# A change to a kernel

A Trainium2 kernel in Tile. Each change is traced through the code before it is run; then its result is given, and at the end why.

## The inputs

From the reference program:

~~~python
kernel_name = 'mk_decoder_postln_d1_seqx_r2_0d2d95'
~~~

The reference program's inputs, by name, type and shape:

~~~text
x: float32 [8, 512, 512]
ctx_1024: float32 [8, 512, 512]
mask_BxS2_bf1: bool [8, 512]
L0_attn_ln_w: float32 [512]
L0_attn_ln_b: float32 [512]
L0_attn_in_proj_w: float32 [512, 2048]
L0_attn_conv_w: float32 [1024, 4]
L0_attn_conv_b: float32 [1024]
L0_attn_x_proj_w: float32 [1024, 64]
L0_attn_dt_proj_w: float32 [32, 1024]
L0_attn_dt_proj_b: float32 [1024]
L0_attn_A_log: float32 [1024, 16]
L0_attn_D_param: float32 [1024]
L0_attn_out_proj_w: float32 [1024, 512]
L0_attn_res_scale: float32 [1]
L0_xattn_Wq: float32 [512, 512]
L0_xattn_bq: float32 [512]
L0_xattn_Wk: float32 [512, 512]
L0_xattn_bk: float32 [512]
L0_xattn_Wv: float32 [512, 512]
L0_xattn_bv: float32 [512]
L0_xattn_Wo: float32 [512, 512]
L0_xattn_bo: float32 [512]
L0_ffn_wg: float32 [32, 512]
L0_ffn_w1: float32 [32, 512, 512]
L0_ffn_w2: float32 [32, 512, 512]
L0_ffn_w3: float32 [32, 512, 512]
L0_ffn_sw1: float32 [512, 512]
L0_ffn_sw2: float32 [512, 512]
L0_ffn_sw3: float32 [512, 512]
~~~

## The kernel

This version passes the check below. Parts that the changes do not touch are left out, as marked.

~~~python
# ... lines 1 to 5 stand in the diff
from concourse.masks import make_identity
F32 = mybir.dt.float32
I32 = mybir.dt.int32
U8 = mybir.dt.uint8
AF = mybir.ActivationFunctionType
ALU = mybir.AluOpType
AX = mybir.AxisListType
PSUM = bass.MemoryType.PSUM
DRAM = bass.MemoryType.DRAM
P = 128
B, S, D = 8, 512, 512
DC = D // P
EPS = 1e-5
LN_EXP = "natural_log_exp_and_others"
DI = 1024
NST = 16
RANK = 32
CC = DI // P
T = 256
NT_ = T // P
NG = NST // 4
NQ = 4
QP = P // NQ
NB = 4
NPB = 3
NH = 16
HD = 32
SC = S // P
E = 32
K = 4
G = 8
EG = E // G
LG = 4
N = B * S
CAP = int(1.25 * N * K / E)
# ... lines 41 to 46 stand in the diff
    mv = pool.tile([P, n, 2], F32, tag=f"{name}mv")
    for j, t in enumerate(tiles):
        st = pool.tile([P, 6], F32, tag=f"{name}st")
        nc.vector.bn_stats(st, t)
        nc.vector.bn_aggr(mv[:, j, :], st)
    v = pool.tile([P, n], F32, tag=f"{name}v")
    nc.vector.tensor_scalar(v, mv[:, :, 1], EPS, None, ALU.add)
    def roots():
        r = pool.tile([P, n], F32, tag=f"{name}r")
        nc.scalar.activation(r, v, AF.Ln)
        nc.scalar.activation(r, r, AF.Exp, scale=-0.5)
        def scaled():
            m = pool.tile([P, n], F32, tag=f"{name}m")
            nc.vector.tensor_tensor(m, v, r, ALU.mult)
            nc.vector.tensor_tensor(m, m, r, ALU.mult)
            nc.vector.tensor_scalar(m, m, -0.5, 1.5, ALU.mult, ALU.add)
            nc.vector.tensor_tensor(r, r, m, ALU.mult)
            less = pool.tile([P, n], F32, tag=f"{name}less")
            nc.vector.scalar_tensor_tensor(less, mv[:, :, 0], -1.0, r, ALU.mult, ALU.mult)
            for j, (t, o) in enumerate(zip(tiles, outs)):
                nc.scalar.activation(o, t, AF.Identity, bias=less[:, j : j + 1], scale=r[:, j : j + 1])
            if then:
# ... lines 69 to 75 stand in the diff
    cp = ctx.enter_context(tc.tile_pool(name="l_const", bufs=1))
    sm = ctx.enter_context(tc.tile_pool(name="l_small", bufs=2))
    gm = ctx.enter_context(tc.tile_pool(name="l_gate", bufs=1))
    p1 = ctx.enter_context(tc.tile_pool(name="l_p1", bufs=1))
    p2 = ctx.enter_context(tc.tile_pool(name="l_p2", bufs=2))
    p3 = ctx.enter_context(tc.tile_pool(name="l_p3", bufs=2))
    dp = ctx.enter_context(tc.tile_pool(name="l_dram", bufs=2, space=DRAM))
    psm = ctx.enter_context(tc.tile_pool(name="l_psm", bufs=2, space=PSUM))
    psy = ctx.enter_context(tc.tile_pool(name="l_psy", bufs=1, space=PSUM))
    pss = ctx.enter_context(tc.tile_pool(name="l_pss", bufs=2, space=PSUM))
    pso = ctx.enter_context(tc.tile_pool(name="l_pso", bufs=1, space=PSUM))
    ident = cp.tile([P, P], F32, name="l_ident")
    make_identity(nc, ident)
    def const(name, shape, src):
        t = cp.tile(shape, F32, name=f"l_{name}")
        nc.sync.dma_start(t, src)
        return t
    def rows(w):
        return w.rearrange("(c p) f -> p c f", p=P)
    def pieces():
        w_in, w_out = rows(a["in_proj_w"]), rows(a["out_proj_w"])
        xs = [w_in[:, :, 2 * q * P : 2 * (q + 1) * P] for q in range(CC // 2)]
        zs = [w_in[:, :, DI + 2 * q * P : DI + 2 * (q + 1) * P] for q in range(CC // 2)]
        outs = [w_out[:, 2 * q : 2 * q + 2, :] for q in range(CC // 2)]
        n = B * (S // T)
        order = list(xs)
        for i in range(n):
            order += (outs if i else []) + zs + (xs if i + 1 < n else [])
        order += outs
        got = []
        for n, src in enumerate(order + [None]):
            nxt = None
            if src is not None:
                nxt = mp.tile([P, 4 * 2 * P], F32, tag="wm", name="wm", bufs=3).rearrange(
                    "p (c f) -> p c f", c=src.shape[1]
                )
                nc.sync.dma_start(nxt, src)
            got.append(nxt)
            for _ in range((0, 0, 2, 1)[min(n, 3)]):
                yield got.pop(0)
    def begun(it):
        first = next(it)
        return chain([first], it)
    x0 = mp.tile([P, NT_, D], F32, tag="xt", name="xt")
    nc.sync.dma_start(x0, a["x"][0, 0:T, :].rearrange("(j p) d -> p j d", p=P))
    piece = begun(pieces())
    lnw = const("lnw", [P, DC], a["ln_w"])
    lnb = const("lnb", [P, DC], a["ln_b"])
# ... lines 124 to 130 left out
    bq = cp.tile([P, DC], F32, name="l_bq")
    bk = cp.tile([P, DC], F32, name="l_bk")
    bv = cp.tile([P, DC], F32, name="l_bv")
    bo = cp.tile([P, D], F32, name="l_bo")
    wg = cp.tile([P, DC, E], F32, name="l_wg")
# ... lines 136 to 151 left out
    before = cp.tile([P, P], F32, name="l_before")
    nc.gpsimd.affine_select(
        out=before, in_=ones, pattern=[[1, P]], compare_op=ALU.is_gt, fill=0.0, base=0, channel_multiplier=-1
    )
    lower = cp.tile([P, G, G], F32, name="l_lower")
    nc.gpsimd.affine_select(
# ... lines 158 to 160 left out
        compare_op=ALU.is_gt,
# ... lines 162 to 165 left out
    masked = cp.tile([P, SC, E + K], F32, name="l_masked")
    nc.gpsimd.memset(masked[:, :, E:], -2.0)
    tops = cp.tile([P, SC, 8], F32, name="l_tops")
    first = cp.tile([P, E], F32, name="l_first")
    nc.gpsimd.iota(first, pattern=[[CAP, E]], base=-SLOTS, channel_multiplier=0, allow_small_or_imprecise_dtypes=True)
    first = first.unsqueeze(1).to_broadcast([P, SC, E])
    taken = cp.tile([P, SC + 1, E], F32, name="l_taken")
    nc.gpsimd.memset(taken, 0.0)
    qas, kas = [], []
    for i in range(NPB):
        qas.append(cp.tile([P, S], F32, name=f"l_qa{i}"))
        kas.append(cp.tile([P, S], F32, name=f"l_ka{i}"))
# ... lines 178 to 182 left out
    def big(tag, name):
        return p1.tile([P, SC * (ROW if tag == "s1" else D)], F32, tag=tag, name=name)
    def quad(tag, name):
        return big(tag, name)[:, 0 : DC * S].rearrange("p (c t) -> p c t", c=DC)
    zero = big("s3", "zero")[:, 0:ROW]
    nc.gpsimd.memset(zero, 0.0)
    nc.gpsimd.iota(zero.bitcast(I32)[:, D + E :], pattern=[[0, 1]], base=N, channel_multiplier=1)
    nc.sync.dma_start(based[N : N + P, :], zero[:, 0:D])
    def clear(e):
        nc.sync.dma_start(
            xbuf[e * CAP : (e + 1) * CAP, :].rearrange("(j p) d -> p j d", p=P),
            zero.unsqueeze(1).to_broadcast([P, CJ, ROW]),
        )
    def later_constants():
# ... lines 197 to 200 left out
        for i in range(NPB):
            for r0 in (HD + 1, 2 * HD + HD + 1):
                nc.sync.dma_start(
                    kas[i][r0 : r0 + 1, :].rearrange("p (c t) -> p c t", c=DC),
                    ones[0:1, :].unsqueeze(1).to_broadcast([1, DC, P]),
# ... lines 206 to 211 left out
    left, clock = [], []
    def wait(part):
        return (clock[0] + 3 if clock else 0), part
    def behind(part):
        return (clock[0] + 3 - (clock[0] + 2) % 3 if clock else 0), part
    def settle(force=False):
        due, later = [], []
        for x in left:
            (due if force or not clock or x[0] <= clock[0] else later).append(x)
        for _, part in due:
            rest = part()
            if rest:
                later.append(rest if isinstance(rest, tuple) else (0, rest))
# ... lines 225 to 232 left out
    def norm_x(f):
        xt = f["xt"]
        xs = [xt[:, j, :] for j in range(NT_)]
        return layernorm(nc, sm, xs, xs, "ln1", wait)
    def flip_x(q, f):
        if q == 0:
            f["xnT"], f["xs"] = mp.tile([P, DC, T], F32, tag="xnT", name="xnT"), {}
        xn, xnT = f["xt"], f["xnT"]
        ps = psm.tile([P, 2, T], F32, tag="mm", name="ps_t")
# ... lines 242 to 252 left out
    def project(f, name):
        w = next(piece)
        ps = psm.tile([P, 2, T], F32, tag="mm", name=name)
        for i in range(2):
            for dc in range(DC):
                nc.tensor.matmul(
# ... lines 259 to 262 left out
                    stop=(dc == DC - 1),
                )
        return ps
    def convolve(t, q, f):
        c0 = 2 * q
        ps = project(f, "ps_x")
        def first_tap():
# ... lines 270 to 277 left out
            f["xs"][q] = xs = mp.tile([P, 2, T], F32, tag="xs", name="xs", bufs=5)
            for i in range(2):
                c = c0 + i
                nc.scalar.activation(
                    xs[:, i, :], xp[:, i, 0:T], AF.Identity, bias=cb[:, c : c + 1], scale=cw[:, c, 0:1]
                )
            def other_taps():
                for i in range(2):
                    acc = xs[:, i, :]
# ... lines 287 to 292 left out
    def gate_x(q, f):
        if q == 0:
            f["zs"] = mp.tile([P, CC, T], F32, tag="zs", name="zs")
        ps = project(f, "ps_z")
        return lambda: nc.scalar.copy(f["zs"][:, 2 * q : 2 * q + 2, :], ps) and None
# ... lines 298 to 301 left out
    def x_proj(f):
        psd = psm.tile([P, 2, T], F32, tag="mm", name="ps_d")
        for c in range(CC):
            nc.tensor.matmul(
                psd[0:64, 0, :], w_x[:, c, :], f["xs"][c // 2][:, c % 2, :], start=(c == 0), stop=(c == CC - 1)
# ... lines 307 to 313 left out
    def bcast(f, g):
        got = []
        for r0 in (g, NST + g):
# ... lines 317 to 319 left out
            got.append(t.unsqueeze(1).to_broadcast([P, NB, T]))
        f["bc", g] = got
    def repeat(f, q, what, jj):
        f["rep", what, q, jj] = to = mp.tile([P, 2, 2, T], F32, tag="rep", name="rep", bufs=5)
        for j in range(2):
            r0 = (2 * jj + j) * QP
            src = f["ready", q][what][r0 : r0 + QP].rearrange("c i t -> c (i t)")
            nc.sync.dma_start(
                to[:, j].rearrange("p i t -> p (i t)"), src.unsqueeze(1).to_broadcast([QP, NQ, 2 * T])
            )
    def prepare(q, f):
        ps = psm.tile([P, 2, T], F32, tag="mm", name="ps_dt")
# ... lines 332 to 336 left out
        def exponentials():
# ... lines 338 to 348 left out
            def both():
# ... lines 350 to 352 left out
                nc.vector.tensor_tensor(dtx, dt, f["xs"][q], ALU.mult)
                f["ready", q] = dt, dtx
                return wait(timesD)
            def timesD():
                for i in range(2):
                    c = 2 * q + i
                    nc.scalar.activation(
                        f["xs"][q][:, i, :], f["xs"][q][:, i, :], AF.Identity, scale=dpar[:, c : c + 1]
                    )
            return wait(both)
# ... lines 363 to 370 left out
    def carry(t, q, g, jj):
        last = state[:, q, g, jj].unsqueeze(2)
        h = mp.tile([P, NB, T + 1], F32, tag="h", name="h", bufs=6)
# ... lines 374 to 383 left out
    def keep(t, q, g, jj, h):
        if t < S // T - 1:
            nc.scalar.copy(state[:, q, g, jj].unsqueeze(2), h[:, :, T : T + 1])
    def collect(f, q, g, jj, h):
# ... lines 388 to 391 left out
        hs, xs = (f.pop("half"), h), f["xs"][q]
        def products():
            if g == 0:
                f["py"] = psy.tile([P, 2, T], F32, tag="py", name="py")
                nc.tensor.matmul(f["py"], ident, xs, start=True, stop=False)
            for j in range(NQ):
                nc.tensor.matmul(
                    f["py"][j * QP : (j + 1) * QP, :, :],
                    fold,
                    hs[j // 2][:, 2 * (j % 2) : 2 * (j % 2) + 2, 0:T],
                    start=False,
                    stop=g == NG - 1,
                )
        return products
    def gated(q, f):
        f["xs"].pop(q)
        pair = f["zs"][:, 2 * q : 2 * q + 2, :]
        nc.vector.tensor_tensor(pair, pair, f["py"], ALU.mult)
# ... lines 410 to 413 left out
    def back(half, b, t, f):
        if half == 0:
            f["po"] = [psm.tile([P, D], F32, tag="mm", name="po") for j in range(NT_)]
        yg, o, pos = f["zs"], f["o"], f["po"]
        for q in range(half * CC // 4, (half + 1) * CC // 4):
            w = next(piece)
# ... lines 420 to 427 left out
        def norm():
# ... lines 429 to 432 left out
            to = x1d[r0 : r0 + T, :].rearrange("(j p) d -> p j d", p=P)
            return layernorm(nc, sm, outs, outs, "ln2", wait, lambda: nc.sync.dma_start(to, o))
        return wait(norm)
    loaded = {}
    def load(name):
        loaded[name] = w = p2.tile([P, DC, D], F32, tag="wa", name="wa")
# ... lines 439 to 443 left out
    def pick(b, x2t, x2T, st):
        pl = psm.tile([P, SC, E], F32, tag="mm", name="ps_l")
        for j in range(SC):
            for dc in range(DC):
                nc.tensor.matmul(
                    pl[:, j, :], x2T[:, dc, j * P : (j + 1) * P], wg[:, dc, :], start=(dc == 0), stop=(dc == DC - 1)
                )
        return wait(lambda: choose(b, x2t, pl, st))
    def choose(b, x2t, pl, st):
        m1 = new([1], "g_m1")
        nc.vector.tensor_reduce(m1, pl, AX.X, ALU.max)
        sc = new([E], "g_sc")
        nc.vector.tensor_tensor(sc, pl, wide(m1, [E]), ALU.subtract)
# ... lines 457 to 459 left out
        nc.vector.tensor_tensor(sc, sc, wide(m1, [E]), ALU.mult)
# ... lines 461 to 466 left out
        both = p3.tile([P, D], F32, tag="row", name="g_eq").rearrange("p (n j g h) -> p n j g h", n=2, j=SC, g=G)
        eq, gt = both[:, 0], both[:, 1]
        nc.vector.tensor_tensor(eq, other, own, ALU.is_equal)
        nc.vector.tensor_tensor(eq, eq, lower.unsqueeze(1).to_broadcast(square), ALU.mult)
        nc.vector.tensor_tensor(gt, other, own, ALU.is_gt)
        nc.vector.tensor_tensor(gt, gt, eq, ALU.add)
        nc.vector.tensor_reduce(rank.unsqueeze(3), gt, AX.X, ALU.add)
        nc.vector.tensor_scalar(rank, rank, float(LG), None, ALU.is_lt)
        kept = rank.unsqueeze(3).to_broadcast([P, SC, G, EG])
        w4 = masked[:, :, 0:E].rearrange("p j (g e) -> p j g e", g=G)
        nc.vector.tensor_tensor(w4, sc.rearrange("p j (g e) -> p j g e", g=G), kept, ALU.mult)
        nc.vector.tensor_scalar(rank, rank, -1.0, None, ALU.add)
        nc.vector.tensor_tensor(w4, w4, kept, ALU.add)
        return wait(lambda: best(b, x2t, sc, st)) if b < B - 1 else best(b, x2t, sc, st)
    def best(b, x2t, sc, st):
        for j in range(SC):
            nc.vector.max(tops[:, j, :], masked[:, j, 0:E])
        ws = new([1], "g_ws")
        nc.vector.tensor_reduce(ws, tops[:, :, 0:K], AX.X, ALU.add)
        nc.vector.memset(tops[:, :, K:], -2.0)
        for j in range(SC):
            nc.vector.match_replace(masked[:, j, :], tops[:, j, :], masked[:, j, :], -3.0)
        any_ = new([E], "g_any")
        nc.vector.tensor_scalar(any_, masked[:, :, 0:E], -2.5, None, ALU.is_lt)
        def weights():
            nc.vector.tensor_scalar(ws, ws, 1e-9, None, ALU.add)
            nc.vector.reciprocal(ws, ws)
            nc.vector.memset(masked[:, :, E:], -2.0)
            nc.vector.tensor_tensor(sc, sc, any_, ALU.mult)
            nc.vector.tensor_tensor(x2t[:, :, D : D + E], sc, wide(ws, [E]), ALU.mult)
            nc.gpsimd.iota(
                x2t.bitcast(I32)[:, :, D + E :], pattern=[[P, SC], [0, 1]], base=b * S, channel_multiplier=1
            )
            return wait(lambda: place(any_, st))
        if b < B - 1:
            return wait(weights)
        st["place"] = weights()[1]
    def place(any_, st):
        flat = any_.rearrange("p j e -> p (j e)")
        pbn = psm.tile([P, 2, SC * E], F32, tag="mm", name="ps_b")
        pb, pn = pbn[:, 0, :], pbn[:, 1, :]
        nc.tensor.matmul(pb, before, flat, start=True, stop=True)
        nc.tensor.matmul(pn, ones, flat, start=True, stop=True)
        return wait(lambda: locate(any_, pb, pn, st))
    def locate(any_, pb, pn, st):
        for j in range(SC):
            nc.vector.tensor_tensor(taken[:, j + 1, :], taken[:, j, :], pn[:, j * E : (j + 1) * E], ALU.add)
        pos = new([E], "g_sc")
        nc.vector.tensor_tensor(
            pos, pb.rearrange("p (j e) -> p j e", j=SC), taken[:, 0:SC, :], ALU.add
        )
        nc.vector.tensor_copy(taken[:, 0, :], taken[:, SC, :])
        fits = new([E], "g_fits")
        nc.vector.tensor_scalar(fits, pos, float(CAP), None, ALU.is_lt)
        nc.vector.tensor_tensor(pos, pos, first, ALU.add)
        nc.vector.tensor_tensor(pos, pos, fits, ALU.mult)
        nc.vector.scalar_tensor_tensor(pos, pos, float(SLOTS + 1), any_, ALU.add, ALU.mult)
        for j in range(SC):
# ... lines 525 to 530 stand in the diff
    def send(j, st):
        for k in range(K):
            put = nc.gpsimd.indirect_dma_start(
                out=xbuf,
                out_offset=bass.IndirectOffsetOnAxis(ap=st["dest"][:, j, k : k + 1], axis=0),
                in_=st["x2t"][:, j, :],
                in_offset=None,
                bounds_check=SLOTS - 1,
                oob_is_err=False,
            )
            tc.declare_no_dep(put.ins, group="slots", reason="other slots")
            tc.add_to_no_dep_group("slots", put.ins)
    kept = {}
    def sources(b):
        st, todo = {}, []
        def begin():
            load("Wv")
            st["cT"] = cT = quad("s2", "cT")
            nc.sync.dma_start(cT, rows(a["ctx"][b]))
            st["mk"] = mk = p1.tile([P, S], U8, tag="mk", name="mk")
            nc.sync.dma_start(mk, a["mask"][b : b + 1, :].to_broadcast([P, S]))
            kept[b] = [dp.tile([S, D], F32, tag="vd", name="vd"), dp.tile([D, S], F32, tag="kd", name="kd")]
        def values(pc):
            if pc == 0:
                load("Wk")
            w, cT = loaded["Wv"], st["cT"]
            ps = dense(lambda dc: cT[:, dc, pc * P : (pc + 1) * P], lambda dc: w[:, dc, :])
            def put():
                v = p3.tile([P, D], F32, tag="row", name="v")
                nc.scalar.copy(v, ps)
                nc.sync.dma_start(kept[b][0][pc * P : (pc + 1) * P, :], v)
            return put
        def keys(oc):
            if oc == 0 and b:
                load("Wq")
            w, cT = loaded["Wk"], st["cT"]
            ps = dense(lambda dc: w[:, dc, oc * P : (oc + 1) * P], lambda dc: cT[:, dc, :])
            def put():
                k = p3.tile([P, D], F32, tag="row", name="k")
                nc.vector.scalar_tensor_tensor(k, ps, bk[:, oc : oc + 1], st["mk"], ALU.add, ALU.mult)
                nc.sync.dma_start(kept[b][1][oc * P : (oc + 1) * P, :], k)
            return put
        todo.append((0, begin, False))
        for j in range(SC):
            todo.append((3.4, lambda j=j: values(j), False))
        for j in range(DC):
            todo.append((3.4, lambda j=j: keys(j), False))
        return todo
    def dense(lhs, rhs):
        ps = psm.tile([P, S], F32, tag="mm", name="ps_p")
        for dc in range(DC):
            nc.tensor.matmul(ps, lhs(dc), rhs(dc), start=(dc == 0), stop=(dc == DC - 1))
        return ps
    def units(b):
        st = {}
        todo = []
        def begin():
            if b == B - 1:
                load("Wq")
            st["x1T"] = quad("s1", "x1T")
# ... lines 591 to 597 left out
        def fetch(j):
            st["xr", j] = xr = p2.tile([P, D], F32, tag="xr", name="xr")
            nc.sync.dma_start(xr, x1d[b * S + j * P : b * S + (j + 1) * P, :])
        def flip(j):
# ... lines 602 to 604 left out
            ps = psm.tile([P, DC, P], F32, tag="mm", name="ps_tr")
            for dc in range(DC):
                nc.tensor.transpose(ps[:, dc, :], xr[:, dc * P : (dc + 1) * P], ident)
            return lambda: nc.scalar.copy(st["x1T"][:, :, j * P : (j + 1) * P], ps) and None
        def queries(oc):
            if oc == 0:
                load("Wo")
                st["qT"] = quad("s3", "qT")
# ... lines 613 to 617 left out
        def spread(i):
            n = (b * NH // 2 + i) % NPB
            st[i] = qa, ka = qas[n], kas[n]
            for j in range(2):
# ... lines 622 to 625 left out
                nc.sync.dma_start(ka[r1 + HD : r1 + HD + 1, :], filld[b : b + 1, :])
# ... lines 627 to 659 left out
        def gather(i, kc):
            if kc == 0:
                st["po"] = pso.tile([P, S], F32, tag="po", name="po")
                if i == 0:
                    st["attT"] = quad("s2", "attT")
            po, eT = st["po"], st.pop(("eT", i, kc))
            for j in range(2):
                nc.tensor.matmul(
                    po[j * 2 * HD : (j + 1) * 2 * HD, :],
# ... lines 669 to 675 left out
            def split():
                raw = p3.tile([P, D], F32, tag="row", name="raw")
                nc.scalar.copy(raw, po)
                if i % 2 == 0:
                    st["total"] = p1.tile([P, S], F32, tag="total", name="total")
                attT, total, oc = st["attT"], st["total"], i // 2
                for j in range(2):
                    r0, r1 = (0, HD) if j == 0 else (3 * HD, 2 * HD)
                    to = slice((i % 2) * 2 * HD + j * HD, (i % 2) * 2 * HD + (j + 1) * HD)
                    nc.sync.dma_start(attT[to, oc, :], raw[r0 : r0 + HD, :])
                    nc.sync.dma_start(total[to, :], raw[r1 : r1 + HD, :])
            return split
        def divide(oc):
            attT, total = st["attT"], st["total"]
            late = wait if oc < DC - 1 else lambda part: part
# ... lines 691 to 702 left out
        def output(lt):
            if lt == 0:
                st["x2t"] = big("s1", "x2t").rearrange("p (j r) -> p j r", j=SC)
# ... lines 706 to 717 left out
        def flip2(j):
            if j == 0:
                load("sw3")
                st["x2T"] = quad("s3", "x2T")
            ps = psm.tile([P, DC, P], F32, tag="mm", name="ps_tr")
            for dc in range(DC):
                nc.tensor.transpose(ps[:, dc, :], st["x2"][j][:, dc * P : (dc + 1) * P], ident)
            return lambda: nc.scalar.copy(st["x2T"][:, :, j * P : (j + 1) * P], ps) and None
        def hidden(name, ic):
            x2T = st["x2T"]
            if name == "sw1" and ic == 0:
                st["hT"] = quad("s2", "hT")
            if name == "sw3" and ic == 0:
                load("sw2")
            w, hT = loaded[name], st["hT"]
            ps = dense(lambda dc: w[:, dc, ic * P : (ic + 1) * P], lambda dc: x2T[:, dc, :])
            def use():
                if name == "sw3":
                    if "silu" in st:
                        return st["silu"][0], use
                    nc.vector.tensor_tensor(hT[:, ic, :], hT[:, ic, :], ps, ALU.mult)
                    return
                nc.scalar.copy(hT[:, ic, :], ps)
                if ic == DC - 1:
                    st["silu"] = behind(lambda: st.pop("silu") and silu(hT))
                    return st["silu"]
            return use
        def shared(j):
            w, hT = loaded["sw2"], st["hT"]
            pz = dense(lambda dc: hT[:, dc, j * P : (j + 1) * P], lambda dc: w[:, dc, :])
            def out():
# ... lines 749 to 751 left out
                nc.sync.dma_start(based[r0 : r0 + P, :], z)
            return out
        def add(weight, fn, *args, dry=False):
            todo.append((weight, lambda: fn(*args), dry))
        more = sources(b + 1) if b + 1 < B else []
        todo += more[:-SC]
# ... lines 758 to 760 left out
        for j in range(SC):
            todo += more[j - SC : len(more) + j - SC + 1]
            add(0.5, flip, j)
        for j in range(DC):
# ... lines 765 to 769 left out
        def max_at(m):
            if late:
                add(0.4, negate, late.pop(), dry=True)
            if m < pairs * SC:
                add(0.9, maximum, m // SC, m % SC)
                if m % SC == SC - 1:
                    late.append(m // SC)
# ... lines 777 to 795 left out
        end = b == B - 1
# ... lines 797 to 799 left out
        for ic in range(DC):
            add(3.4, hidden, "sw1", ic, dry=(ic == 0))
            if ic == 0 and not end:
                add(1.5, lambda: pick(b, st["x2t"], st["x2T"], st))
        for ic in range(DC):
            add(3.4, hidden, "sw3", ic)
            if end and ic == 0:
                add(0.5, lambda: st["place"]())
            if ic == 1 and end:
# ... lines 809 to 813 left out
    def biases():
        nc.vector.tensor_scalar(bq, bq, HD**-0.5, None, ALU.mult)
        mu8 = p3.tile([P, D], F32, tag="row", name="mu8").bitcast(U8)[0:B, 0:S]
        nc.sync.dma_start(mu8, a["mask"])
        fl = p3.tile([P, D], F32, tag="row", name="fl")
        nc.vector.tensor_copy(fl[0:B, :], mu8)
        nc.vector.tensor_scalar(fl[0:B, :], fl[0:B, :], -1.0, 1e8, ALU.add, ALU.mult)
        nc.sync.dma_start(filld, fl[0:B, :])
        rep = p3.tile([P, D], F32, tag="row", name="rep")
        psb = psm.tile([P, D], F32, tag="mm", name="ps_bo")
        for dc in range(DC):
            nc.vector.tensor_copy(rep[:, dc * P : (dc + 1) * P], bv[:, dc : dc + 1].to_broadcast([P, P]))
            nc.tensor.matmul(
                psb, rep[:, dc * P : (dc + 1) * P], loaded["Wo"][:, dc, :], start=(dc == 0), stop=(dc == DC - 1)
            )
        nc.vector.tensor_tensor(bo, bo, psb, ALU.add)
    chunks = [(b, t) for b in range(B) for t in range(S // T)]
    steps = [(q, g, jj) for q in range(CC // 2) for g in range(NG) for jj in range(2)]
    def do(fn, *args, first=False):
# ... lines 833 to 836 left out
        if rest:
            left.append(rest if isinstance(rest, tuple) else (0, rest))
    def finish_silu(*tiles):
        if not clock:
# ... lines 841 to 848 left out
    for q in range(DC // 2):
# ... lines 850 to 854 left out
    silu(*f["xs"].values())
# ... lines 856 to 868 left out
    ahead, products = carry(0, 0, 0, 0), None
    old, side, cleared, held = None, [], 0, None
    clock.append(0)
    for i, (b, t) in enumerate(chunks):
        nf = {}
        after = chunks[i + 1] if i + 1 < len(chunks) else None
# ... lines 875 to 878 left out
        for k, (q, g, jj) in enumerate(steps):
# ... lines 880 to 885 left out
            parts = []
            def part(fn, *args, first=False):
                parts.append((do, fn, *args, first))
# ... lines 889 to 892 left out
            if k == 8:
                parts.append((finish_silu, f["zs"]))
# ... lines 895 to 898 left out
            if after:
                if k == 8:
                    part(norm_x, nf)
                if k == 11:
                    for j in range(DC // 2):
# ... lines 904 to 906 left out
                if k == 22:
                    parts.append((finish_silu, *nf["xs"].values()))
# ... lines 909 to 917 left out
            for m, x in enumerate(parts):
                thirds[round((m + 0.5) * 3 / len(parts) - 0.5) if x[0] is do else 1].append(x)
            def run(m):
                clock[0] += 1
# ... lines 922 to 928 left out
            more = qf is f or after
            if k % 8 == 6 and more:
                repeat(qf, nq, 0, 1)
            if k % 8 == 1:
                if k > 1:
                    gated(q - 1, f)
                elif old:
                    gated(CC // 2 - 1, old[2])
            if i == 0 and k == 0:
                load("Wo")
            if i == 0 and k == 2:
                biases()
            if k == 0 and old:
                twice_x(*old)
            if k == 5 and after:
                load_x(*after, nf)
            run(0)
            scan(das[n % 2], h)
            n += 1
            if k + 1 < len(steps) or after:
                then = steps[(k + 1) % len(steps)]
                ahead = carry(t if k + 1 < len(steps) else after[1], *then)
                decays(f if k + 1 < len(steps) else nf, *then, das[n % 2])
                if k % 8 == 5 and more:
                    repeat(qf, nq, 0, 0)
                    repeat(qf, nq, 1, 0)
                if k % 8 == 6 and more:
                    repeat(qf, nq, 1, 1)
            if held:
                keep(*held)
            held = t, q, g, jj, h
            run(1)
            if products:
                products()
            products = collect(f, q, g, jj, h)
            run(2)
            while i < 2 and cleared < E * (i * len(steps) + k - 6) // (2 * len(steps) - 7):
                clear(cleared)
                cleared += 1
        while t and side:
            _, fn, alone = side.pop(0)
            do(fn, first=alone)
        old = (b, t, f)
        f = nf
    clock.clear()
    products()
    gated(CC // 2 - 1, old[2])
    twice_x(*old)
    for j in range(2):
        do(back, j, *old, first=True)
    dry()
# ... lines 980 to 994 stand in the diff
    def load(e):
        got = {}
        got["x"] = xe = p2.tile([P, CJ, ROW], F32, tag="xe", name="xe")
        start = nc.sync.dma_start if e else nc.scalar.dma_start
        nc.sync.dma_start(xe, xbuf[e * CAP : (e + 1) * CAP, :].rearrange("(j p) d -> p j d", p=P))
        for n in ("w1", "w3", "w2"):
            got[n] = w = wp.tile([P, DC, D], F32, tag=n, name=n)
            start(w, a[n][e].rearrange("(c p) f -> p c f", p=P))
        return got
    def A(w, i, j):
        return w[:, 2 * j : 2 * j + 2, i * FH : (i + 1) * FH]
    def BW(w, j, k):
        return w[:, 2 * j : 2 * j + 2, k * FH : (k + 1) * FH]
    def B(x, j, k):
        return x[:, 2 * j : 2 * j + 2, k * HALF : (k + 1) * HALF]
    def sums_w(got, n):
        w = got[n]
        s1, s2, s4 = (wp.tile([P, 2, FH], F32, tag=f"{n}s{i}", name="s", bufs=1 if n == "hT" else 2) for i in (1, 2, 4))
        got[n, "s"] = s1, s2, A(w, 1, 0), s4
        for o, x, y, op in (
            (s1, A(w, 1, 0), A(w, 1, 1), ALU.add),
            (s2, s1, A(w, 0, 0), ALU.subtract),
            (A(w, 1, 0), A(w, 0, 0), A(w, 1, 0), ALU.subtract),
            (s4, A(w, 0, 1), s2, ALU.subtract),
        ):
            nc.vector.tensor_tensor(o, x, y, op)
            yield
    def flip(got, j):
        if j == 0:
            got["xT"] = p2.tile([P, DC, CAP], F32, tag="xT", name="xT")
# ... lines 1025 to 1031 stand in the diff
        got["t"] = t1, t2, B(x, 0, 1), t4
        nc.vector.tensor_tensor(t1, B(x, 0, 1), B(x, 0, 0), ALU.subtract)
        nc.vector.tensor_tensor(t2, B(x, 1, 1), t1, ALU.subtract)
        nc.vector.tensor_tensor(B(x, 0, 1), B(x, 1, 1), B(x, 0, 1), ALU.subtract)
        nc.vector.tensor_tensor(t4, B(x, 1, 0), t2, ALU.subtract)
    def sums_w2(got):
        w = got["w2"]
        got["t2"] = t1, t2, t3, t4 = [wp.tile([P, 2, FH], F32, tag=f"w2t{i}", name="t", bufs=1) for i in range(4)]
        for o, x, y in (
            (t1, BW(w, 0, 1), BW(w, 0, 0)),
            (t2, BW(w, 1, 1), t1),
            (t3, BW(w, 1, 1), BW(w, 0, 1)),
            (t4, BW(w, 1, 0), t2),
# ... lines 1045 to 1054 stand in the diff
        x, hT = got["xT"], got["hT"]
        t1, t2, t3, t4 = got["t"]
        ws = [(got[n], *got[n, "s"]) for n in ("w1", "w3")]
        both = range(2)
        def keep(ps, m, tag):
            v = p2.tile([P, HALF], F32, tag=f"{tag}{m}", name=tag)
# ... lines 1061 to 1067 stand in the diff
            else:
                v = ps
            if m:
# ... lines 1071 to 1106 stand in the diff
        t1, t2, t3, t4 = got["t2"]
        both = range(2)
        ys = [p2.tile([P, D], F32, tag="y", name="y", bufs=CJ + 2) for j in range(CJ)]
        def weight(j):
            return xe[:, j, D + e : D + e + 1]
        def keep(ps, r, tag, j):
            v = p2.tile([P, HALF], F32, tag=f"{tag}{r}", name=tag)[:, 0:FH]
            nc.scalar.activation(v, ps, AF.Identity, scale=weight(j))
            return v
        def use(j, k, ps, more):
            nc.vector.scalar_tensor_tensor(ys[j][:, k * FH : (k + 1) * FH], ps, weight(j), more, ALU.mult, ALU.add)
        def put(j):
            nc.gpsimd.indirect_dma_start(
                out=based,
                out_offset=bass.IndirectOffsetOnAxis(ap=xe.bitcast(I32)[:, j, D + E :], axis=0),
                in_=ys[j],
                in_offset=None,
                bounds_check=N + P - 1,
                compute_op=ALU.add,
            )
        for _ in sums_w(got, "hT"):
            pass
        s1, s2, s3, s4 = got["hT", "s"]
# ... lines 1130 to 1147 stand in the diff
            product(xs[r], s2, r, t2, more=True)
            pu.append(keep(xs[r], r, "pu", r))
# ... lines 1150 to 1156 stand in the diff
            product(xs[r], s3, r, t3, more=True)
            use(2 + r, 1, xs[r], p5[r])
        next(side, None)
        for r in both:
            product(zs[r], s4, r, BW(w2, 1, 1), more=True)
            use(r, 1, zs[r], pu[r])
            put(r)
        next(side, None)
        for r in both:
            product(xs[r], A(hT, 1, 1), r, t4, more=True)
            nc.scalar.activation(ys[2 + r][:, 0:FH], xs[r], AF.Identity, scale=weight(2 + r))
            put(2 + r)
    def between(nxt):
        sums = sums_w(nxt, "w3")
        for j in range(CJ):
            flip(nxt, j)
            if j == CJ - 1:
                sums_x(nxt)
            next(sums, None)
            yield
    nxt = load(0)
    for j in range(CJ):
        flip(nxt, j)
    sums_x(nxt)
    for n in ("w1", "w3"):
        for _ in sums_w(nxt, n):
            pass
# ... lines 1184 to 1189 stand in the diff
def finish(ctx, tc, based, out):
    nc = tc.nc
    sm = ctx.enter_context(tc.tile_pool(name="c_small", bufs=4))
    pp = ctx.enter_context(tc.tile_pool(name="c_p", bufs=4))
    tc.keep_in_program_order(nc.scalar.preload_act_table_set(LN_EXP))
    last = None
    def sums(i):
        rows = slice(i * S, (i + 1) * S)
        acc = pp.tile([P, SC, D], F32, tag="acc", name="acc")
        nc.sync.dma_start(acc, based[rows, :].rearrange("(p j) d -> p j d", j=SC))
        mv = sm.tile([P, SC, 2], F32, tag="mv", name="mv")
        for j in range(SC):
            st = sm.tile([P, 6], F32, tag="st", name="st")
            nc.vector.bn_stats(st, acc[:, j, :])
            nc.vector.bn_aggr(mv[:, j, :], st)
        v = sm.tile([P, SC], F32, tag="v", name="v")
        nc.vector.tensor_scalar(v, mv[:, :, 1], EPS, None, ALU.add)
        r = sm.tile([P, SC], F32, tag="r", name="r")
        nc.scalar.activation(r, v, AF.Ln)
        nc.scalar.activation(r, r, AF.Exp, scale=-0.5)
        return rows, acc, mv, v, r
    def end(rows, acc, mv, v, r):
        m = sm.tile([P, SC], F32, tag="m", name="m")
        nc.vector.tensor_tensor(m, v, r, ALU.mult)
        nc.vector.tensor_tensor(m, m, r, ALU.mult)
        nc.vector.tensor_scalar(m, m, -0.5, 1.5, ALU.mult, ALU.add)
        nc.vector.tensor_tensor(r, r, m, ALU.mult)
        nc.vector.scalar_tensor_tensor(m, mv[:, :, 0], -1.0, r, ALU.mult, ALU.mult)
        o = pp.tile([P, SC, D], F32, tag="o", name="o")
        for j in range(SC):
            nc.scalar.activation(o[:, j, :], acc[:, j, :], AF.Identity, bias=m[:, j : j + 1], scale=r[:, j : j + 1])
        nc.scalar.dma_start(out[rows, :].rearrange("(p j) d -> p j d", j=SC), o)
    for i in range(B):
        now = sums(i)
        if last:
            end(*last)
        last = now
# ... lines 1227 to 1242 stand in the diff
    import numpy as np
    import concourse.bacc as bacc
    from concourse.bass_utils import run_bass_kernel_spmd
    names = {"x": "x", "ctx_1024": "ctx", "mask_BxS2_bf1": "mask"}
    def cols(v):
        return v.reshape(-1, P).T
    layouts = {
        "ctx": lambda v: v.transpose(0, 2, 1),
        "mask": lambda v: v.view(np.uint8),
        "ln_w": cols, "ln_b": cols, "conv_b": cols, "dt_proj_b": cols, "D_param": cols, "bq": cols, "bk": cols,
        "Wq": lambda v: v.T, "Wk": lambda v: v.T, "Wv": lambda v: v.T, "Wo": lambda v: v.T, "wg": lambda v: v.T,
    }
    nc = bacc.Bacc("TRN2", target_bir_lowering=False, num_devices=1)
    arrays, args = {}, {}
    for name, v in inputs.items():
        short = names.get(name) or name.split("_", 2)[2]
        v = np.ascontiguousarray(layouts.get(short, lambda v: v)(np.asarray(v)))
        arrays[f"in_{short}"] = v
        args[short] = nc.dram_tensor(f"in_{short}", v.shape, mybir.dt.from_np(v.dtype), kind="ExternalInput").ap()
    out = nc.dram_tensor("out", (N, D), F32, kind="ExternalOutput").ap()
    with tile.TileContext(nc) as tc:
        program(tc, args, out)
    r = run_bass_kernel_spmd(nc, [arrays], core_ids=[0])
    return np.asarray(r.results[0]["out"]).reshape(B, S, D)
~~~

## The check

Each version is built for the chip and then run in the instruction-level simulator with its race detector on. The run must end, and the outputs must be finite and agree with the reference within bounds. A version can fail by a data race, a semaphore race, a deadlock, NaN or inf, wrong values, a read of memory that it has not written, or a refusal by the build. The simulator fills memory that was never written with NaN and refuses most reads of bytes that still belong to an earlier tile. Tile gives a tile its slot at its first write; tiles of one tag take their slots in the order in which the code first writes them, while other ready work may be reordered; a deadlock over slots is found when the kernel is built. The race detector takes semaphore waits and drains, with what follows from them, as order. Queue order serves between TensorE's matmuls and transposes, except in the row-tile case below; on another engine it does not order a compute instruction's write after an earlier compute instruction's read, whatever the distance. It also counts as data races, when nothing orders them, two engines on one PSUM bank and 32-partition quadrant, reads included; two matmuls from different row tiles of one tiling mode into one bank and quadrant; and two Pool instructions in which different Q7 cores both read or both write the same 16 partitions, the cores being counted from each operand's start partition. A wait on an engine's compute instruction covers its earlier compute instructions. Most reads of SBUF or PSUM bytes last written under another tensor's name are refused, padding included.

## Change 1, to the kernel above

~~~diff
--- before.py
+++ after.py
@@ -1,5 +1,5 @@
 from contextlib import ExitStack
-from itertools import chain
+from itertools import chain, cycle
 import concourse.bass as bass
 import concourse.tile as tile
 from concourse import mybir
@@ -41,6 +41,8 @@
 SLOTS = E * CAP
 CJ = CAP // P
 HALF = CAP // 2
+COLS = tuple(range(160, HALF + 1, 32))
+PE = mybir.EngineType.PE
 ROW = D + E + 1
 def layernorm(nc, pool, tiles, outs, name, wait=lambda part: part, then=None):
     n = len(tiles)
@@ -69,7 +71,7 @@
                 then()
         return wait(scaled)
     return wait(roots)
-def layers(ctx, tc, a, x1d, filld, based, xbuf):
+def layers(ctx, tc, a, x1d, filld, based, xbuf, arm):
     nc = tc.nc
     mp = ctx.enter_context(tc.tile_pool(name="l_mamba", bufs=1))
     bcp = ctx.enter_context(tc.tile_pool(name="l_bc", bufs=2 * NST // NG))
@@ -525,6 +527,12 @@
             nc.vector.max(tops[:, j, :], pos[:, j, :])
         st["dest"] = dest = gm.tile([P, SC, K], I32, tag="g_dest", name="dest")
         nc.vector.tensor_scalar(dest, tops[:, :, 0:K], -1.0, None, ALU.add)
+        if not clock:
+            many, more = taken[:, SC, :], taken[:, 1, :]
+            nc.vector.tensor_scalar(more, many, float(2 * COLS[0]), None, ALU.is_gt)
+            for c in COLS[1:-1]:
+                to = arm if c == COLS[-2] else more
+                nc.vector.scalar_tensor_tensor(to, many, float(2 * c), more, ALU.is_gt, ALU.add)
         if clock:
             for j in range(SC):
                 send(j, st)
@@ -980,15 +988,19 @@
     for _, fn, alone in units(B - 1):
         do(fn, first=alone)
     dry()
-def experts(ctx, tc, a, xbuf, based):
+def experts(ctx, tc, a, xbuf, based, arm):
     nc = tc.nc
     cp = ctx.enter_context(tc.tile_pool(name="e_const", bufs=1))
     wp = ctx.enter_context(tc.tile_pool(name="e_w", bufs=2))
     p2 = ctx.enter_context(tc.tile_pool(name="e_p2", bufs=2))
-    psx = ctx.enter_context(tc.tile_pool(name="e_psx", bufs=3, space=PSUM))
-    psy = ctx.enter_context(tc.tile_pool(name="e_psy", bufs=2, space=PSUM))
+    psh = ctx.enter_context(tc.tile_pool(name="e_psh", bufs=1, space=PSUM))
     pst = ctx.enter_context(tc.tile_pool(name="e_pst", bufs=1, space=PSUM))
-    pso = ctx.enter_context(tc.tile_pool(name="e_pso", bufs=2, space=PSUM))
+    def ring(n, width, name):
+        held = [psh.tile([P, width], F32, name=f"{name}{i}") for i in range(n)]
+        for t in held:
+            nc.vector.memset(t, 0.0)
+        return cycle(held)
+    xh, yh, oh = ring(3, HALF, "ps_x"), ring(2, HALF, "ps_y"), ring(2, D, "ps_o")
     ident = cp.tile([P, P], F32, name="e_ident")
     make_identity(nc, ident)
     FH = D // 2
@@ -1025,7 +1037,8 @@
         ps = pst.tile([P, D], F32, tag="tr", name="ps_t")
         for dc in range(DC):
             nc.tensor.transpose(ps[:, dc * P : (dc + 1) * P], got["x"][:, j, dc * P : (dc + 1) * P], ident)
-        nc.vector.tensor_copy(got["xT"][:, :, j * P : (j + 1) * P], ps.rearrange("p (c t) -> p c t", c=DC))
+        to = got["xT"].rearrange("p c (k t) -> p c k t", k=2)[:, :, :, j * P // 2 : (j + 1) * P // 2]
+        nc.vector.tensor_copy(to, ps.rearrange("p (c t k) -> p c k t", c=DC, k=2))
     def sums_x(got):
         x = got["xT"]
         t1, t2, t4 = (p2.tile([P, 2, HALF], F32, tag=f"t{i}", name="t") for i in (1, 2, 4))
@@ -1045,10 +1058,10 @@
         ):
             nc.vector.tensor_tensor(o, x, y, ALU.subtract)
             yield
-    def product(ps, w, r, x, more=False):
+    def product(ps, w, r, x, more=False, cols=None):
         for n in range(2):
             nc.tensor.matmul(
-                ps, w[:, n, r * P : (r + 1) * P], x[:, n, :], start=not more and n == 0, stop=n == 1,
+                ps[:, 0:cols], w[:, n, r * P : (r + 1) * P], x[:, n, 0:cols], start=not more and n == 0, stop=n == 1,
                 skip_group_check=more,
             )
     def hidden(got, r, side):
@@ -1061,7 +1074,7 @@
             nc.scalar.copy(v, ps)
             return v
         def use(m, i, k, ps, more=None):
-            to = hT[:, 2 * i + r, k * HALF : (k + 1) * HALF]
+            to = hT.rearrange("p c (t k) -> p c t k", k=2)[:, 2 * i + r, :, k]
             if more is not None:
                 v = more if m else to
                 nc.vector.tensor_tensor(v, ps, more, ALU.add)
@@ -1071,36 +1084,34 @@
                 nc.vector.tensor_tensor(to, to, v, ALU.mult)
             else:
                 nc.scalar.activation(to, v, AF.Silu)
-        p1, pu, p5 = [], [], []
-        xs = [None, None]
-        for m, (w, s1, s2, s3, s4) in enumerate(ws):
-            xs[m] = psx.tile([P, HALF], F32, tag="h", name="ps_h")
-            product(xs[m], A(w, 0, 0), r, B(x, 0, 0))
-            p1.append(keep(xs[m], m, "p1"))
-        for m, (w, s1, s2, s3, s4) in enumerate(ws):
-            ps = psy.tile([P, HALF], F32, tag="h2", name="ps_h")
-            product(ps, A(w, 0, 1), r, B(x, 1, 0))
-            use(m, 0, 0, ps, p1[m])
+        def products(more, *parts):
+            for n in tc.Switch({PE: got["arm"]}, len(COLS)):
+                for ps, w, t in parts:
+                    product(ps, w, r, t, more, COLS[n])
+        xs = [next(xh) for m in both]
+        products(False, *((xs[m], A(ws[m][0], 0, 0), B(x, 0, 0)) for m in both))
+        p1 = [keep(xs[m], m, "p1") for m in both]
+        ys = [next(yh) for m in both]
+        products(False, *((ys[m], A(ws[m][0], 0, 1), B(x, 1, 0)) for m in both))
+        for m in both:
+            use(m, 0, 0, ys[m], p1[m])
         next(side, None)
-        for m, (w, s1, s2, s3, s4) in enumerate(ws):
-            product(xs[m], s2, r, t2, more=True)
-            pu.append(keep(xs[m], m, "pu"))
+        products(True, *((xs[m], ws[m][2], t2) for m in both))
+        pu = [keep(xs[m], m, "pu") for m in both]
         next(side, None)
-        ys = []
-        for m, (w, s1, s2, s3, s4) in enumerate(ws):
-            ys.append(psy.tile([P, HALF], F32, tag="h2", name="ps_h"))
-            product(ys[m], s1, r, t1)
-            p5.append(keep(ys[m], m, "p5"))
+        ys = [next(yh) for m in both]
+        products(False, *((ys[m], ws[m][1], t1) for m in both))
+        p5 = [keep(ys[m], m, "p5") for m in both]
         next(side, None)
-        for m, (w, s1, s2, s3, s4) in enumerate(ws):
-            product(xs[m], s3, r, t3, more=True)
+        products(True, *((xs[m], ws[m][3], t3) for m in both))
+        for m in both:
             use(m, 1, 1, xs[m], p5[m])
-        for m, (w, s1, s2, s3, s4) in enumerate(ws):
-            product(ys[m], s4, r, B(x, 1, 1), more=True)
+        products(True, *((ys[m], ws[m][4], B(x, 1, 1)) for m in both))
+        for m in both:
             use(m, 0, 1, ys[m], pu[m])
         next(side, None)
-        for m, (w, s1, s2, s3, s4) in enumerate(ws):
-            product(xs[m], A(w, 1, 1), r, t4, more=True)
+        products(True, *((xs[m], A(ws[m][0], 1, 1), t4) for m in both))
+        for m in both:
             use(m, 1, 0, xs[m])
     def give(e, got, side):
         xe, hT, w2 = got["x"], got["hT"], got["w2"]
@@ -1130,18 +1141,19 @@
         next(side, None)
         xs, p1, pu, p5 = [], [], [], []
         for r in both:
-            xs.append(psx.tile([P, HALF], F32, tag="h", name="ps_o")[:, 0:FH])
+            xs.append(next(xh)[:, 0:FH])
             product(xs[r], A(hT, 0, 0), r, BW(w2, 0, 0))
             p1.append(keep(xs[r], r, "p1", r))
         j = CJ - 1
-        po = pso.tile([P, D], F32, tag="po", name="po")
-        for ic in range(DC):
-            nc.tensor.matmul(po, hT[:, ic, j * P : (j + 1) * P], w2[:, ic, :], start=(ic == 0), stop=(ic == DC - 1))
+        po = next(oh)
+        for n in tc.Switch({PE: got["arm"]}, len(COLS)):
+            for ic in range(DC if 2 * COLS[n] > j * P else 0):
+                nc.tensor.matmul(po, hT[:, ic, j * P : (j + 1) * P], w2[:, ic, :], start=(ic == 0), stop=(ic == DC - 1))
         nc.scalar.activation(ys[j], po, AF.Identity, scale=weight(j))
         put(j)
         next(side, None)
         for r in both:
-            ps = psy.tile([P, HALF], F32, tag="h2", name="ps_o")[:, 0:FH]
+            ps = next(yh)[:, 0:FH]
             product(ps, A(hT, 0, 1), r, BW(w2, 1, 0))
             use(r, 0, ps, p1[r])
         for r in both:
@@ -1150,7 +1162,7 @@
         next(side, None)
         zs = []
         for r in both:
-            zs.append(psy.tile([P, HALF], F32, tag="h2", name="ps_o")[:, 0:FH])
+            zs.append(next(yh)[:, 0:FH])
             product(zs[r], s1, r, t1)
             p5.append(keep(zs[r], r, "p5", 2 + r))
         for r in both:
@@ -1184,6 +1196,7 @@
     for e in range(E):
         got, nxt = nxt, load(e + 1) if e + 1 < E else None
         got["hT"] = p2.tile([P, DC, CAP], F32, tag="hT", name="hT", bufs=1)
+        got["arm"] = nc.tensor.value_load(arm[0:1, e : e + 1])
         for r in range(2):
             hidden(got, r, sums_w2(got) if r == 0 else sums_w(nxt, "w1") if nxt else iter(()))
         give(e, got, between(nxt) if nxt else iter(()))
@@ -1227,16 +1240,17 @@
     end(*last)
 def program(tc, a, out):
     nc = tc.nc
-    with tc.tile_pool(name="dram", bufs=1, space=DRAM) as dram:
+    with tc.tile_pool(name="dram", bufs=1, space=DRAM) as dram, tc.tile_pool(name="one", bufs=1) as one:
         x1d = dram.tile([N, D], F32, name="x1d")
         filld = dram.tile([B, S], F32, name="filld")
         based = dram.tile([N + P, D], F32, name="based")
         xbuf = dram.tile([SLOTS, ROW], F32, name="xbuf")
+        arm = one.tile([P, E], I32, name="arm")
         nc.scalar.preload_act_table_set(LN_EXP)
         with ExitStack() as ctx:
-            layers(ctx, tc, a, x1d, filld, based, xbuf)
+            layers(ctx, tc, a, x1d, filld, based, xbuf, arm)
         with ExitStack() as ctx:
-            experts(ctx, tc, a, xbuf, based)
+            experts(ctx, tc, a, xbuf, based, arm)
         with ExitStack() as ctx:
             finish(ctx, tc, based, out)
 def kernel(**inputs):
~~~

### Trace

1. Hunks in order.
- `cycle` imported; `COLS` = (160, 192, 224, 256, 288, 320), as `CAP` = 640, `HALF` = 320, `CJ` = 5.
- `layers` takes `arm`.
- `locate`, when `clock` is empty: VectorE writes `taken[:, 1, :]` and the I32 tile `arm`.
- `experts`: pools `psx`, `psy`, `pso` give way to `psh` with seven persistent PSUM tiles, zeroed by VectorE, handed out by `xh`, `yh`, `oh`.
- `flip`: the copy into `xT` splits even and odd slots.
- `product`: `cols` trims output and moving operand.
- `use`: strided write into `hT`.
- `hidden`: both `m` run together inside `tc.Switch` on PE.
- `give`: ring tiles; the `po` matmuls run in some arms only.
- Expert loop: `nc.tensor.value_load` of `arm[0:1, e]`.
- `program`: pool `one` holds `arm` [128, 32].

2. Is `arm` written, and with what? `clock.clear()` precedes `units(B - 1)`, whose `st["place"]()` leads to `locate` with `clock` empty. `many` = `taken[:, 4, :]` is the count over all batches, equal on all partitions through `ones`. `more` = (many > 320); `COLS[1:-1]` adds thresholds 384, 448, 512, 576, the last into `arm`. So `arm` lies in 0..5 and indexes six arms. Arm n < 5 implies many ≤ 2·`COLS[n]`; arm 5 covers 640 slots. The scratch `taken[:, 1, :]` was read earlier by the `pos` add; Tile orders that write after the read. All SBUF operands start at partition 0. Pool `one` outlives both phases, so the name holds.

3. PSUM space. `HALF` tiles are 1280 B, padded to a bank: 3 + 2. `oh` has 2 × 2048 B, `pst` 1. Total 8 of 8 banks, provided the three tiles of a ring get separate slots. `name=f"{name}{i}"` differs per tile, the form used by `qas` in the `bufs=1` pool `cp`, whose three tiles are live together. An fp32 VectorE memset into PSUM is a legal 4-byte write.

4. Layout of `xT`. `ps` column = dc·128 + 2t + k, t in 0..63. Target column = k·320 + j·64 + t. For j = 0: slots 0, 1 land at 0 and 320. For j = 2: columns 128..191 and 448..511. For j = 4: 256..319 and 576..639. Both views are [128, 4, 2, 64]; every column is written. Column u of half k is slot 2u + k, so slots below 2·cols sit in columns 0..cols−1 of each half. `sums_x` is columnwise and pairs u with u.

5. `use`: `hT[:, c, t, k]` is column 2t + k, the slot order again, shape [128, 320], matching `ps`. Each r writes (i, k) = (0,0), (1,1), (0,1), (1,0), so chunks r and 2 + r are fully written before `give`. Operand map: `ws[m]` = (w, s1, s2, s3, s4); `ws[m][2]` with `t2`, `[1]` with `t1`, `[3]` with `t3`, `[4]` with `B(x, 1, 1)` agree with the removed loops.

6. Ring turns. `xh`: r = 0 takes 0, 1; r = 1 takes 2, 0; `give` takes 1, 2; six per expert, so e = 15 and e = 31 repeat this. At most two are live. `yh`: the second `ys` pair returns tiles 0, 1 after `use(m, 0, 0, ...)` read them; in `give` the `ps` pair is read before `zs` rewrites it. The old tags' release waits go; each reuse is now a write-after-read on one tile, tracked by Tile. No live group is overwritten.

7. Accumulation bits. The Trainium skill, "PSUM — Partial Sum Buffer", states that a first matmul clears the bits of the whole bank on the quadrants written and leaves unwritten data in place. Every group in one expert uses the same `COLS[n]`, starts with `start=True`, and later `more=True` matmuls hit exactly those columns. In `give`, `cols=None` gives `ps[:, 0:None]`, all 256 columns. VectorE's memset precedes any group.

8. Stale columns. `keep` and `use` read all 320 columns, though arm 0 writes 160. The memset wrote every byte under the tile's own name, so no unwritten read. Later the tail holds earlier products. Can it grow to inf? Columns 256..319 come only from `hidden`, from `xT` data. Columns 160..255 of `xh` and `yh` can hold `give` outputs, which are linear in `hT`; `hT` = silu(a)·b of stale a, b is then quadratic, feeding the next `give`. The feedback needs cols < 256, that is many ≤ 448, on many successive experts, while the mean count is 4096·4/32 = 512, and outputs of magnitude above 1. An expert with cols ≥ 256 resets it. The inputs are not given; the risk is small.

9. Do stale slots spoil real rows? In `give`, Strassen pairs slot block r with block 2 + r: slot s with s + 256, for s < 256. Stale slots begin at 320 or later, so a real slot such as 100 is paired with 356. The terms cancel algebraically for finite values, leaving fp32 rounding of the stale magnitude. `p1` and `pu` scale by `weight(r)`, `p5` by `weight(2 + r)`. Empty slots carry weight 0 from `clear` and row index N + p from the `iota` in `zero`, so they add 0 to the dump rows.

10. `po`: j·P = 512; 2·`COLS[n]` > 512 holds for arms 4 and 5. Arms 0..3 are empty on PE and have many ≤ 512, so all of block 4 is empty with weight 0. ScalarE reads the memset zeros or an earlier finite `po`; the product is 0.

11. Synchronisation across `tc.Switch`. Only PE instructions stand inside: `next(side, None)`, `keep` and `use` lie outside, and no tile is allocated within an arm. ScalarE and VectorE wait on matmuls inside arms, with empty arms in the `po` switch, where PE has no instruction to carry an increment. How the switch balances semaphores, and whether the register from `value_load` is ordered after VectorE's write of `arm`, lies in the builder; the Trainium skill does not say. The switch count is 7·2 + 1 per expert, each using one loaded value. `value_load` for e is written after the previous `give`.

12. Bank collisions: `xs[0]` and `xs[1]` are different banks. With m = 0 the readers of `ys[0]` are VectorE in `use`, then ScalarE in `keep` after a new matmul group, then VectorE in `use` again after the `s4` matmuls; in `use(m, 1, 0, xs[m])` one reader follows the matmul. Two engines on one persistent tile remain tracked per bank by Tile.

13. Weighing. Indices, layout, banks and accumulation close. No fault is certain from the printed lines. The riskiest new access is the full-width read of ring tiles and of `po` where the arm wrote less or nothing; `nc.vector.memset(t, 0.0)` closes it, with weight 0 for empty slots. What remains open is the builder's handling of the PE-only switch, its empty arms and `value_load`, which could bring a refusal or a race. The forecast is a pass.

Verdict before the run: it passes the check (chance of passing: 62 in 100).

### Result

The version passed the check.

## Why change 1 passed

A near version read memory that it had not written, or went out of bounds:

~~~text
RuntimeError: Attempt to read data for psum tensor ps_h_21649 (id: 1318) accessed memory that's potentially conflicting with
  - ps_h_21288 (line 1088, 
~~~

From that version to this one (the hunks that bear on the fault; 3 others are left out):

~~~diff
--- before.py
+++ after.py
@@ -994,8 +994,12 @@
     wp = ctx.enter_context(tc.tile_pool(name="e_w", bufs=2))
     p2 = ctx.enter_context(tc.tile_pool(name="e_p2", bufs=2))
-    psx = ctx.enter_context(tc.tile_pool(name="e_psx", bufs=3, space=PSUM))
-    psy = ctx.enter_context(tc.tile_pool(name="e_psy", bufs=2, space=PSUM))
+    psh = ctx.enter_context(tc.tile_pool(name="e_psh", bufs=1, space=PSUM))
     pst = ctx.enter_context(tc.tile_pool(name="e_pst", bufs=1, space=PSUM))
-    pso = ctx.enter_context(tc.tile_pool(name="e_pso", bufs=2, space=PSUM))
+    def ring(n, width, name):
+        held = [psh.tile([P, width], F32, name=f"{name}{i}") for i in range(n)]
+        for t in held:
+            nc.vector.memset(t, 0.0)
+        return cycle(held)
+    xh, yh, oh = ring(3, HALF, "ps_x"), ring(2, HALF, "ps_y"), ring(2, D, "ps_o")
     ident = cp.tile([P, P], F32, name="e_ident")
     make_identity(nc, ident)
@@ -1085,10 +1089,8 @@
                 for ps, w, t in parts:
                     product(ps, w, r, t, more, COLS[n])
-        def room(pool, tag):
-            return [pool.tile([P, HALF], F32, tag=tag, name="ps_h") for m in both]
-        xs = room(psx, "h")
+        xs = [next(xh) for m in both]
         products(False, *((xs[m], A(ws[m][0], 0, 0), B(x, 0, 0)) for m in both))
         p1 = [keep(xs[m], m, "p1") for m in both]
-        ys = room(psy, "h2")
+        ys = [next(yh) for m in both]
         products(False, *((ys[m], A(ws[m][0], 0, 1), B(x, 1, 0)) for m in both))
         for m in both:
@@ -1098,5 +1100,5 @@
         pu = [keep(xs[m], m, "pu") for m in both]
         next(side, None)
-        ys = room(psy, "h2")
+        ys = [next(yh) for m in both]
         products(False, *((ys[m], ws[m][1], t1) for m in both))
         p5 = [keep(ys[m], m, "p5") for m in both]
@@ -1140,9 +1142,9 @@
         xs, p1, pu, p5 = [], [], [], []
         for r in both:
-            xs.append(psx.tile([P, HALF], F32, tag="h", name="ps_o")[:, 0:FH])
+            xs.append(next(xh)[:, 0:FH])
             product(xs[r], A(hT, 0, 0), r, BW(w2, 0, 0))
             p1.append(keep(xs[r], r, "p1", r))
         j = CJ - 1
-        po = pso.tile([P, D], F32, tag="po", name="po")
+        po = next(oh)
         for n in tc.Switch({PE: got["arm"]}, len(COLS)):
             for ic in range(DC if 2 * COLS[n] > j * P else 0):
@@ -1185,7 +1187,4 @@
             next(sums, None)
             yield
-    for pool, tag, n in ((psx, "h", 3), (psy, "h2", 2), (pso, "po", 2)):
-        for _ in range(n):
-            nc.vector.memset(pool.tile([P, D if tag == "po" else HALF], F32, tag=tag, name="ps_0"), 0.0)
     nxt = load(0)
     for j in range(CJ):
~~~

The exposed place is the full-width PSUM read after a trimmed write. `product` writes only `ps[:, 0:cols]`, as few as 160 of 320 columns, and arms 0..3 write nothing to `po`. Yet `keep` (`nc.scalar.copy(v, ps)`), `use` and the `po` activation read the whole tile. The deciding rule comes from the check and the message: most reads of SBUF or PSUM bytes last written under another tensor's name are refused, this one among them.

In the near version `room` took a fresh `pool.tile(..., name="ps_h")` each time, and the memsets went to throwaway tiles named `ps_0`. The columns beyond `cols` therefore still belonged to an earlier tile in that slot. The message names `ps_h_21649` read against `ps_h_21288`; the reader is likely `keep` or `use`.

Here `ring` holds seven persistent tiles, and `nc.vector.memset(t, 0.0)` writes every byte under the name that is later read. Slots beyond 2·`COLS[n]` are empty, with weight 0 and a dump row index from `zero`.

The Trainium skill, "PSUM — Partial Sum Buffer", says bytes a matmul leaves unwritten keep their old data and stay readable, so the near version would likely have read similar stale values on a chip (not run). Before this change every matmul wrote all the columns that were read afterwards.

The trace in hindsight. Step 8 decided it, with step 10 for `po`. Step 8 is right in "An expert with cols ≥ 256 resets it", which speaks of the feedback through columns 160..255; columns 256..319 can stay stale longer, but they hold only products of `xT` data or the zeros of the memset. Its bound "many ≤ 448" for cols < 256 recounts correctly, but the growth argument rested on inputs that are not given. Step 11 rested on builder behaviour that is not printed. The pass settles, for these inputs in the simulator, that the PE-only `tc.Switch`, its empty arms and `value_load` build and order correctly, that 8 banks suffice, and that stale tails stay finite.

To carry over. When a change trims a matmul's output columns at run time while readers keep the full width, check that the same tile, under the same name, was written in full beforehand. A memset on an earlier tile of the same tag does not count for the simulator.
